# A change to a kernel

A Trainium2 kernel in raw Bass. Each change is traced through the code before it is run; then its result is given, and at the end why.

## The inputs

The reference program's inputs, by name, type and shape:

~~~text
x: float32 [1, 128, 256]
ctx_1024: float32 [1, 12544, 256]
mask_BxSxS2_bf0: bool [1, 128, 12544]
L0_xattn_Wq: float32 [256, 256]
L0_xattn_bq: float32 [256]
L0_xattn_Wk: float32 [256, 256]
L0_xattn_bk: float32 [256]
L0_xattn_Wv: float32 [256, 256]
L0_xattn_bv: float32 [256]
L0_attn_Wqvk: float32 [256, 768]
L0_attn_Wo: float32 [256, 256]
L0_ffn_w_gate: float32 [768, 256]
L0_ffn_w_up: float32 [768, 256]
L0_ffn_w_down: float32 [256, 768]
~~~

## The kernel

This version passes the check below. Parts that the changes do not touch are left out, as marked.

~~~python
import concourse.bass as bass
from concourse import mybir
from contextlib import ExitStack
H = 16
HD = 16
D = H * HD
Q = 128
SK = 12544
F = 768
P = 128
DC = D // P
KT = SK // P
T = 7
NB = KT // T
BK = T * P
HK = BK // 2
HT = H // DC
PR = H // 2
SLOTS = 3
STRIDE = SLOTS + 1
SR = 96
VW = HD + 1
TILE_ROWS = P // 4
NG = H // 2
PIECES = 4
UP = (6, 8)
GROUPS = [range(g + w * UP[0], g + UP[0] + w * UP[1]) for g in range(0, T * PR, sum(UP)) for w in range(2)]
UNITS = len(GROUPS)
SLOTS_P = 4
V_TILES = [range(t, min(t + 2, T)) for t in range(0, T, 2)]
NV = len(V_TILES)
PROJECTIONS = (("k", 0, 0), None, ("v", 0), None, ("k", 0, 1), None, ("v", 1), None,
               ("k", 1, 0), None, ("v", 2), None, ("k", 1, 1), None, ("v", 3), None)
ROOT_GUESS = 1597463007.0
LEAST = -3.0e38
MAGIC = 12582912.0
BIG = -float(2 ** 60)
BLOCK = 32
FT = F // P
FH = F // 2
LAG = NG // 2
PREPARE_SLOTS = (5, 3)
WARM_FIRST = 14
WARM = (15, 13, 8, 10, 14, 18, 6, 2)
def perceiver_layer(nc: bass.Bass, x_d, ctx_d, maskn_d, maskt_d, wqn_d, wqr_d, bqn_d, bqr_d, wk_d, bk_d, wv_d, bv_d,
# ... lines 46 to 48 left out
    ALU, ACT, AX = mybir.AluOpType, mybir.ActivationFunctionType, mybir.AxisListType
    k_hi_d = nc.dram_tensor("k_hi_scratch", [NB, DC, P, BK], f32, kind="Internal").ap()
    k_lo_d = nc.dram_tensor("k_lo_scratch", [NB, DC, P, BK], f32, kind="Internal").ap()
    v_d = nc.dram_tensor("v_scratch", [NB, P, T * H * VW], f32, kind="Internal").ap()
    with ExitStack() as stack_of_contexts:
        enter = stack_of_contexts.enter_context
        def sb(name, shape, dt=f32):
            return enter(nc.sbuf_tensor(name, shape, dt))
        def sem(name):
            return enter(nc.semaphore(name))
# ... lines 59 to 64 left out
        WN = 3 * DC * F
# ... lines 66 to 69 left out
        k_stack = sb("k_stack", [P, 2, PR, BK], f32r)
# ... lines 71 to 75 left out
        probs = [area[:, n * UP[0] * 2 * Q:(UP[0] + n * UP[1]) * 2 * Q] for area in (middle, late) for n in range(2)]
# ... lines 77 to 80 left out
        q_stack = sb("q_stack", [P, PR, 2, Q], f32r)
# ... lines 82 to 96 left out
        big_eye = sb("big_eye", [P, P], bf16)
        eye_b = sb("eye_b", [P, P], bf16)
        neg_max = sb("neg_max", [P, H], bf16)
        zeros_b = sb("zeros_b", [P, 512], bf16)
        ones_c = sb("ones_c", [P, 1])
        mask_b = sb("mask_b", [P, 2, BK], bf16)
# ... lines 103 to 119 left out
        ps_a = enter(nc.psum_tensor("ps_a", [P, 7, 512], f32))
        ps_k = enter(nc.psum_tensor("ps_k", [P, 512], f32))
        ps_v = ps_a[:, 6, :]
        UNIT_BANK = (0, UP[0] // 2)
        attended = ps_k[:, :]
        ps_x = ps_a[:, 4, :]
        turn_banks = (ps_v, ps_a[:, 5, :], ps_k[:, :], ps_a[:, 0, :])
        x_in, eye_in, wqn_in, bq_in, masks_in, rows_in = (
            sem(n) for n in ("x_in", "eye_in", "wqn_in", "bq_in", "masks_in", "rows_in"))
        wkv_in, bk_in, bv_in, mask_all_in, attn_w_in, ffn_w_in = (
            sem(n) for n in ("wkv_in", "bk_in", "bv_in", "mask_all_in", "attn_w_in", "ffn_w_in"))
        ctx_in = sem("ctx_in")
        mask_in = [sem(f"mask_in{i}") for i in range(2)]
        mask_t_in = [sem(f"mask_t_in{i}") for i in range(2)]
        hi_stored = [[sem(f"hi_stored{i}{m}") for m in range(DC)] for i in range(2)]
        lo_stored = [sem(f"lo_stored{m}") for m in range(DC)]
        v_stored = [sem(f"v_stored{i}") for i in range(2)]
        stack_in = [sem(f"stack_in{i}") for i in range(2)]
        v_back = [sem(f"v_back{i}") for i in range(2)]
        out_stored = sem("out_stored")
        consts_set, row_mask_clear, wq_spread = (sem(n) for n in ("consts_set", "row_mask_clear", "wq_spread"))
        ctx_hi_ready, ctx_split, w_split = sem("ctx_hi_ready"), sem("ctx_split"), sem("w_split")
        high_chunk, low_context = sem("high_chunk"), sem("low_context")
        max_copied, run_taken = sem("max_copied"), sem("run_taken")
        k_projected, v_projected, v_evacuated = (sem(n) for n in ("k_projected", "v_projected", "v_evacuated"))
        hi_ready, lo_ready = sem("hi_ready"), sem("lo_ready")
        max_scored, max_taken = sem("max_scored"), sem("max_taken")
        row_max_ready, max_rows_ready, max_rows_set = sem("row_max_ready"), sem("max_rows_ready"), sem("max_rows_set")
        scored, exp_done, prob_slots_free, sums_done = (
            sem(n) for n in ("scored", "exp_done", "prob_slots_free", "sums_done"))
        q_ready, q_projected, q_copied, q_spread = sem("q_ready"), sem("q_projected"), sem("q_copied"), sem("q_spread")
        normed, transposed, transposed_copied = sem("normed"), sem("transposed"), sem("transposed_copied")
        flag_asked, flag_summed, flag_ready = sem("flag_asked"), sem("flag_summed"), sem("flag_ready")
        sums_copied, sums_turned = sem("sums_copied"), sem("sums_turned")
        weights_ready = sem("weights_ready")
        q2_projected, k2_projected, v2_projected, q2_copied, k2_copied, v2_copied = (
            sem(n) for n in ("q2_projected", "k2_projected", "v2_projected", "q2_copied", "k2_copied", "v2_copied"))
        self_scored, self_shifted, self_exp, probs_turned, self_attended = (
            sem(n) for n in ("self_scored", "self_shifted", "self_exp", "probs_turned", "self_attended"))
# ... lines 159 to 177 left out
        sig = late[:, 2 * F:3 * F]
        qr = v_in[:, 0:PR * Q].rearrange("p (a q) -> p a q", a=PR)
        qh = v_in[:, PR * Q:2 * PR * Q].rearrange("p (a q) -> p a q", a=PR)
        hidden = late[:, 3 * F:4 * F]
        hidden_t = middle[:, 0:F].rearrange("p (t q) -> p t q", t=FT)
        def wq_rows(c, first, end):
            at, end = (c * PR + first) * P, (c * PR + end) * P
            return down_w[:, at:end] if at < FT * D else wq_rest[:, at - FT * D:end - FT * D]
        def group_heads(u):
            m, e, n = u // 4, u // 2 % 2, u % 2
            rows = ((2, 3), (0, 1)) if n == 0 else ((0, 1), (2, 3))
            return [[(j, m * HT + 2 * j + e) for j in part] for part in rows]
        def copied_rows(u):
            return running[:, 2 * (u ^ 1):2 * (u ^ 1) + 2, :]
        def pair_scores(u, w):
            bank = w * (2 + 2 * (u % 2))
            return ps_a[:, bank:bank + 2, 0:HK]
        def scored_in(slot):
            u = slot // 2
            return (1, u + LAG) if u < LAG else (0, u - LAG)
        block = enter(nc.Block())
        @block.sync
        def _(sp):
            sp.dma_start(x0[:], x_d).then_inc(x_in, 16)
            sp.dma_start(ctx_t, ctx_d[0]).then_inc(ctx_in, 16)
            sp.dma_start(w_kv[:, 0:DC * D], wk_d.rearrange("p c n -> p (c n)")).then_inc(wkv_in, 16)
            sp.dma_start(w_kv[:, DC * D:], wv_d.rearrange("p c n -> p (c n)")).then_inc(wkv_in, 16)
            sp.dma_start(eye[:], eye_d).then_inc(eye_in, 16)
            sp.dma_start(wqn[:], wqn_d).then_inc(wqn_in, 16)
            sp.dma_start(bqn[:], bqn_d).then_inc(bq_in, 16)
            sp.dma_start(head_mask[:], headmask_d).then_inc(masks_in, 16)
            sp.dma_start(causal[:], causal_d).then_inc(masks_in, 16)
            sp.dma_start(bk[:], bk_d).then_inc(bk_in, 16)
# ... lines 211 to 214 left out
            sp.wait_ge(row_mask_clear, 1)
            for slot in range(STRIDE):
                sp.dma_start(bqr[slot::STRIDE, :], bqr_d[0:2 * HD, :]).then_inc(rows_in, 16)
                if slot:
                    sp.dma_start(row_mask[slot::STRIDE, 0:2], pairmask_d[0:2 * HD, :]).then_inc(rows_in, 16)
            sp.dma_start(row_mask[SLOTS::STRIDE, 2:4], pairmask_d[0:2 * HD, :]).then_inc(rows_in, 16)
            sp.dma_start(bv[:], bv_d).then_inc(bv_in, 16)
            sp.dma_start(wqvk[:], wqvk_d).then_inc(attn_w_in, 16)
            sp.dma_start(wo[:], wo_d).then_inc(attn_w_in, 16)
            def load(s):
                sp.wait_ge(ctx_split, s * PIECES)
                sp.dma_start(ctx_t, ctx_d[s]).then_inc(ctx_in, 16)
            def store_keys(s, par, m):
                sp.wait_ge(hi_ready, (s * DC + m + 1) * 2)
                sp.dma_start(k_hi_d[s, m], k_hi[:, par, m, :].bitcast(f32)).then_inc(hi_stored[par][m], 16)
                sp.wait_ge(lo_ready, (s * DC + m + 1) * 2)
                sp.dma_start(k_lo_d[s, m], k_lo[:, m, :].bitcast(f32)).then_inc(lo_stored[m], 16)
            def store_values(s, par):
                sp.wait_ge(v_evacuated, s * NV + NV)
                sp.dma_start(v_d[s], v_new[:, par].rearrange("p t h w -> p (t h w)")).then_inc(v_stored[par], 16)
# ... lines 235 to 241 left out
            def load_keys(b, par):
                for m in range(DC):
                    for slot in range(1, STRIDE):
                        src = (k_lo_d if slot == 2 else k_hi_d)[b, m]
                        sp.dma_start(k_stack[slot::STRIDE, par, m * PR // 2:(m + 1) * PR // 2, :].bitcast(f32),
                                     src.rearrange("(p r) k -> r p k", r=2 * HD)).then_inc(stack_in[par], 16)
            def load_values(b, par):
                sp.dma_start(v_in[:, par * T * H * VW:(par + 1) * T * H * VW], v_d[b]).then_inc(v_back[par], 16)
            def wait_keys_stored(b):
                for m in range(DC):
                    sp.wait_ge(hi_stored[b][m], 16)
                    sp.wait_ge(lo_stored[m], 16 * (b + 1))
# ... lines 254 to 263 left out
            wait_keys_stored(1)
            sp.wait_ge(consts_set, 8)
            load_keys(1, 1)
            sp.wait_ge(v_stored[1], 16)
# ... lines 268 to 279 left out
            with sp.Fori(1, NB // 2) as i:
                for par in range(2):
                    b = i * 2 + par
                    sp.wait_ge(scored, (b - 1) * UNITS)
                    load_keys(b, par)
                    sp.wait_ge(prob_slots_free, (b - 1) * UNITS + SLOTS_P)
                    load_values(b, par)
            sp.wait_ge(out_stored, 16)
        @block.gpsimd
        def _(pool):
# ... lines 290 to 294 left out
            for n, (fill, value) in enumerate(fills[:-2]):
                nc.gpsimd.memset(fill, value).then_inc(consts_set, 1)
                pool.wait_ge(consts_set, n + 1)
            def split_context(s, par, first):
                for n in range(PIECES):
                    pool.wait_ge(ctx_hi_ready, s * PIECES + n + 1)
                    if not first:
                        pool.wait_ge(run_taken, (s - 2) * NG + LAG + n + 1)
                    c, half = n // 2, slice(n % 2 * HK, (n % 2 + 1) * HK)
                    nc.gpsimd.tensor_tensor(ctx_lo[:, par, c, half], ctx_t[:, c * BK:(c + 1) * BK][:, half],
                                            ctx_hi[:, par, c, half].bitcast(f32), ALU.subtract).then_inc(ctx_split, 1)
            def load_rows(s, par, first):
                if not first:
                    pool.wait_ge(mask_in[par], (s - par) * 8)
                    pool.wait_ge(max_scored, (s - 1) * NG)
                pool.dma_start(mask_b[:, par, :], maskn_d[s].bitcast(u8)).then_inc(mask_in[par], 16)
            pool.wait_ge(high_chunk, 1)
            nc.gpsimd.tensor_tensor(ctx_lo[:, 0, 0, :], ctx_t[:, 0:BK], ctx_hi[:, 0, 0, :].bitcast(f32),
                                    ALU.subtract).then_inc(ctx_split, PIECES)
            pool.wait_ge(ctx_split, PIECES)
            load_rows(0, 0, True)
            load_rows(1, 1, True)
            for n, (fill, value) in enumerate(fills[-2:]):
                nc.gpsimd.memset(fill, value).then_inc(consts_set, 1)
                pool.wait_ge(consts_set, len(fills) - 1 + n)
            split_context(1, 1, True)
            pool.wait_ge(q_copied, 1)
            for ab in range(2):
                nc.gpsimd.tensor_scalar(q_stack[:, :, ab, :], qr, row_mask[:, ab:ab + 1], 1.0, ALU.mult,
                                        ALU.mult).then_inc(q_spread, 1)
                nc.gpsimd.tensor_scalar(qh, qr, row_mask[:, 2 + ab:3 + ab], 1.0, ALU.mult, ALU.mult).then_inc(q_spread, 1)
                pool.wait_ge(q_spread, 4 * ab + 1)
                nc.gpsimd.tensor_scalar(q_stack[:, :, ab, :], q_stack[:, :, ab, :].bitcast(f32), row_mask[:, 4:5], 1.0,
                                        ALU.mult, ALU.mult).then_inc(q_spread, 1)
                pool.wait_ge(q_spread, 4 * ab + 3)
                nc.gpsimd.tensor_tensor(q_stack[:, :, ab, :], q_stack[:, :, ab, :].bitcast(f32), qh,
                                        ALU.add).then_inc(q_spread, 1)
                pool.wait_ge(q_spread, 4 * ab + 4)
            with pool.Fori(1, NB // 2) as i:
                split_context(i * 2, 0, False)
                load_rows(i * 2, 0, False)
                split_context(i * 2 + 1, 1, False)
                load_rows(i * 2 + 1, 1, False)
            pool.wait_ge(v_projected, NB * NV)
            pool.wait_ge(ctx_split, NB * PIECES)
            nc.gpsimd.memset(k_stack[SR:SR + 1, 1, :, :].bitcast(f32), 1.0).then_inc(consts_set, 1)
            pool.wait_ge(max_scored, NB * NG)
            for b in range(2):
                pool.wait_ge(mask_in[b], NB * 8)
                pool.dma_start(mask_b[:, b, :], maskt_d[b].bitcast(u8)).then_inc(mask_t_in[b], 16)
            with pool.Fori(1, NB // 2) as i:
                for par in range(2):
                    b = i * 2 + par
                    pool.wait_ge(mask_t_in[par], i * 16)
                    pool.wait_ge(scored, (b - 1) * UNITS)
                    pool.dma_start(mask_b[:, par, :], maskt_d[b].bitcast(u8)).then_inc(mask_t_in[par], 16)
        @block.scalar
        def _(act):
            def high_context(s, par):
                act.wait_ge(ctx_in, s * 16 + 16)
                nc.scalar.copy(ctx_hi[:, par].rearrange("p c k -> p (c k)"), ctx_t).then_inc(ctx_hi_ready, PIECES)
            def high_piece(s, par, n):
                c, half = n // 2, slice(n % 2 * HK, (n % 2 + 1) * HK)
                act.wait_ge(ctx_in, s * 16 + 16)
                nc.scalar.copy(ctx_hi[:, par, c, half], ctx_t[:, c * BK:(c + 1) * BK][:, half]).then_inc(ctx_hi_ready, 1)
            act.wait_ge(ctx_in, 16)
            nc.scalar.copy(ctx_hi[:, 0, 0, :], ctx_t[:, 0:BK]).then_inc(high_chunk, 1)
            nc.scalar.copy(ctx_hi[:, 0, 1, :], ctx_t[:, BK:2 * BK]).then_inc(ctx_hi_ready, PIECES)
            act.wait_ge(wqn_in, 16)
            for rows, pairs in ((wq_rows(0, 0, PR), wqn[:, 0, :]), (wq_rows(1, 0, PR // 2), wqn[:, 1, 0:D // 2]),
                                (wq_rows(1, PR // 2, PR), wqn[:, 1, D // 2:])):
                nc.scalar.copy(rows.rearrange("p (n s) -> p n s", s=STRIDE),
                               pairs.unsqueeze(2).to_broadcast([P, pairs.shape[1], STRIDE])).then_inc(wq_spread, 1)
            act.wait_ge(bk_in, 16)
            act.wait_ge(consts_set, 5)
            def evacuate_keys(s, par, m, n, first):
                act.wait_ge(k_projected, (s * DC + m) * 2 + n + 1)
                if not first and n == 0:
                    act.wait_ge(hi_stored[par][m], (s - par) * 8)
                nc.scalar.activation(k_hi[:, par, m, n * HK:(n + 1) * HK], ps_k[:, 0:HK], ACT.Identity,
                                     bias=bk[:, m:m + 1]).then_inc(hi_ready, 1)
            def evacuate_values(s, par, k):
                act.wait_ge(v_projected, s * NV + k + 1)
                tiles = V_TILES[k]
                nc.scalar.copy(v_new[:, par, tiles[0]:tiles[-1] + 1, :, 0:HD],
                               ps_v[:, 0:len(tiles) * D].rearrange("p (t h d) -> p t h d", t=len(tiles), h=H)
                               ).then_inc(v_evacuated, 1)
            def copy_scores(s, u):
                act.wait_ge(max_scored, s * NG + u + 1)
                if isinstance(s, int) and s == 0:
                    nc.scalar.copy(copied_rows(u), pair_scores(u, 0)).then_inc(run_taken, 1)
                else:
                    act.wait_ge(run_taken, s * NG + u - 1)
                    nc.scalar.copy(staged[:, u % 2], pair_scores(u, 0)).then_inc(max_copied, 1)
            def evacuate(s, par, first, last=False):
                if not first:
                    act.wait_ge(max_scored, (s - 1) * NG)
                    act.wait_ge(v_stored[par], (s - par) * 8)
                for slot, work in enumerate(PROJECTIONS):
                    if first and slot == PREPARE_SLOTS[par]:
                        if par == 1:
                            act.wait_ge(v_projected, s * NV)
                        high_context(s + 1, 1 - par)
                    if slot % 2:
                        continue
                    if work[0] == "v":
                        evacuate_values(s, par, work[1])
                    else:
                        evacuate_keys(s, par, work[1], work[2], first)
                    of_last, u = scored_in(slot)
                    if not (of_last and first and par == 0):
                        copy_scores(s - of_last, u)
                    if not first and not last and slot < 2 * PIECES:
                        if slot == 0:
                            act.wait_ge(v_projected, s * NV)
                        high_piece(s + 1, 1 - par, slot // 2)
            evacuate(0, 0, True)
            evacuate(1, 1, True)
            with act.Fori(1, NB // 2 - 1) as i:
                evacuate(i * 2, 0, False)
                evacuate(i * 2 + 1, 1, False)
            evacuate(NB - 2, 0, False)
            evacuate(NB - 1, 1, False, last=True)
            for u in range(LAG, NG):
                copy_scores(NB - 1, u)
            act.wait_ge(max_rows_ready, 1)
            act.wait_ge(q_spread, 8)
            nc.scalar.mul(q_stack[SR:SR + 1, 0:PR // 2, :, :].rearrange("p a b q -> p (a b q)"),
                          ps_a[SR:SR + 1, 0:2, :].rearrange("p a q -> p (a q)"), 1.0).then_inc(max_rows_set, 1)
            for par in range(2):
                act.wait_ge(v_stored[par], 16 * NB // 2)
            with act.Fori(0, NB // 2) as i:
                for u in range(2 * UNITS):
                    n = i * 2 * UNITS + u
                    act.wait_ge(scored, n + 1)
                    act.wait_ge(prob_slots_free, n + 1)
                    width = len(GROUPS[u % UNITS]) * 2 * Q
                    nc.scalar.activation(probs[u % SLOTS_P][:, 0:width],
                                         ps_a[:, UNIT_BANK[u % 2]:UNIT_BANK[u % 2] + UP[u % 2] // 2, :].rearrange("p a n -> p (a n)"),
                                         ACT.Exp).then_inc(exp_done, 1)
            act.wait_ge(k2_projected, 1)
            nc.scalar.copy(k2_t.rearrange("p m k -> p (m k)"), ps_v[:, 0:D]).then_inc(k2_copied, 1)
            act.wait_ge(v2_projected, 1)
            nc.scalar.copy(v2_sb[:, :, 0:HD], ps_k[:, D:2 * D].rearrange("p (h d) -> p h d", h=H)).then_inc(v2_copied, 1)
            def copy_odd(g):
                act.wait_ge(probs_turned, g + 1)
                nc.scalar.copy(s_probs_t[:, 4 * g:4 * g + 4, :].rearrange("p h q -> p (h q)"),
                               turn_banks[g]).then_inc(odd_copied, 1)
            for g in range(4):
                act.wait_ge(self_shifted, g + 1)
                if g % 2 == 0:
                    for k in range(4):
                        h = 4 * g + k
                        last = nc.scalar.activation(s_probs[:, h, :], ps_a[:, g, k * Q:(k + 1) * Q], ACT.Exp,
                                                    bias=block_max[:, 1, h:h + 1], scale=1.0 / D ** 0.5)
                else:
                    last = nc.scalar.activation(s_probs[:, 4 * g:4 * g + 4, :], s_probs[:, 4 * g:4 * g + 4, :], ACT.Exp,
                                                scale=1.0 / D ** 0.5)
# ... lines 453 to 473 left out
        def _(dve):
            steps = [0]
            def link(instruction):
                steps[0] += 1
                instruction.then_inc(dve_steps, 1)
                dve.wait_ge(dve_steps, steps[0])
            def layernorm(src):
                link(nc.vector.bn_stats(stats[:, 0:6], src))
                link(nc.vector.bn_aggr(stats[:, 8:10], stats[:, 0:6]))
                link(nc.vector.tensor_scalar(small[:, 0:1], stats[:, 9:10], 1e-5, None, ALU.add))
                nc.vector.tensor_scalar(small[:, 1:2], small[:, 0:1], -0.5, None, ALU.mult)
                link(nc.vector.tensor_scalar(small[:, 2:3].bitcast(i32), small[:, 0:1].bitcast(i32), -0.5, ROOT_GUESS,
                                             ALU.mult, ALU.add))
                for n in range(3):
                    y, better = small[:, 2 + n:3 + n], small[:, 3 + n:4 + n]
                    link(nc.vector.tensor_scalar(small[:, 6:7], y, y, small[:, 1:2], ALU.mult, ALU.mult))
                    link(nc.vector.tensor_scalar(better, small[:, 6:7], 1.5, y, ALU.add, ALU.mult))
                return nc.vector.tensor_scalar(xn[:], src, stats[:, 8:9], small[:, 5:6], ALU.subtract, ALU.mult)
            def copy_turned(nth, psum):
                dve.wait_ge(transposed, nth)
                nc.vector.tensor_copy(xt[:, :, :].rearrange("p c q -> p (c q)"), psum).then_inc(transposed_copied, 1)
# ... lines 495 to 508 left out
            def low_keys(s, par, m, n):
                half = slice(n * HK, (n + 1) * HK)
                dve.wait_ge(hi_ready, (s * DC + m) * 2 + n + 1)
                if n == 0 and not (isinstance(s, int) and s == 0):
                    dve.wait_ge(lo_stored[m], s * 16)
                nc.vector.scalar_tensor_tensor(k_lo[:, m, half], ps_k[:, 0:HK], bk[:, m:m + 1],
                                               k_hi[:, par, m, half].bitcast(f32), ALU.add,
                                               ALU.subtract).then_inc(lo_ready, 1)
# ... lines 517 to 531 left out
            dve.wait_ge(flag_summed, 1)
            nc.vector.tensor_scalar(flag_i[0:1, 0:1], ps_a[0:1, 5, 0:1], 0.0, None, ALU.is_gt).then_inc(flag_ready, 1)
            dve.wait_ge(eye_in, 16)
            nc.vector.tensor_scalar(big_eye[:], eye[:], BIG, None, ALU.mult)
# ... lines 536 to 546 left out
            def maximum(s, par, u):
                dve.wait_ge(max_scored, s * NG + u + 1)
                nc.vector.tensor_reduce(block_max[:, par, 2 * u:2 * u + 2], pair_scores(u, 1), AX.X, ALU.max).then_inc(max_taken, 1)
                if not (isinstance(s, int) and s == 0):
                    dve.wait_ge(max_copied, (s - 1) * NG + u + 1)
                    nc.vector.tensor_tensor(copied_rows(u), copied_rows(u), staged[:, u % 2], ALU.max).then_inc(run_taken, 1)
                if u == NG - 1:
                    dve.wait_ge(max_taken, s * NG + NG)
                    nc.vector.tensor_tensor(row_max[:], row_max[:], block_max[:, par, :], ALU.max).then_inc(row_max_ready, 1)
                    dve.wait_ge(row_max_ready, s + 1)
                    dve.wait_ge(run_taken, s * NG + NG)
            def step(s, par, slots=range(0, H, 2)):
                for slot in slots:
                    work = PROJECTIONS[slot]
                    if work[0] == "k":
                        low_keys(s, par, work[1], work[2])
                    of_last, u = scored_in(slot)
                    maximum(s - of_last, (1 - par) if of_last else par, u)
            step(0, 0, range(H - 2 * LAG, H, 2))
            step(1, 1)
            with dve.Fori(1, NB // 2) as i:
                step(i * 2, 0)
                step(i * 2 + 1, 1)
            for u in range(LAG, NG):
                maximum(NB - 1, 1, u)
            width = HK // 2
            while width >= HK // 8:
                link(nc.vector.tensor_tensor(running[:, :, 0:width], running[:, :, 0:width], running[:, :, width:2 * width],
                                             ALU.max))
                width //= 2
            link(nc.vector.tensor_reduce(run_max[:], running[:, :, 0:2 * width], AX.X, ALU.max))
            link(nc.vector.tensor_tensor(row_max[:], row_max[:], run_max[:], ALU.max))
            nc.vector.tensor_scalar(neg_max[:], row_max[:], -1.0, None, ALU.mult).then_inc(row_max_ready, 1)
            dve.wait_ge(max_rows_ready, 2)
            dve.wait_ge(q_spread, 8)
            nc.vector.tensor_scalar(q_stack[SR:SR + 1, PR // 2:PR, :, :].rearrange("p a b q -> p (a b q)"),
                                    ps_a[SR:SR + 1, 2:4, :].rearrange("p a q -> p (a q)"), 1.0, None,
                                    ALU.mult).then_inc(max_rows_set, 1)
            dve.wait_ge(ffn_w_in, 48)
            scale_b = w_scale[:, :].unsqueeze(2).to_broadcast([P, WN // BLOCK, BLOCK])
            rec_b = w_rec[:, :].unsqueeze(2).to_broadcast([P, WN // BLOCK, BLOCK])
            link(nc.vector.tensor_reduce(w_scale[:], w_blocks, AX.X, ALU.max, apply_absolute_value=True))
            link(nc.vector.tensor_scalar(w_scale[:], w_scale[:], 1.0 / 7.0, 1e-12, ALU.mult, ALU.max))
            link(nc.vector.reciprocal(w_rec[:], w_scale[:]))
            link(nc.vector.tensor_tensor(w_blocks, w_blocks, rec_b, ALU.mult))
            link(nc.vector.tensor_scalar(w_raw, w_raw, MAGIC, MAGIC, ALU.add, ALU.subtract))
            link(nc.vector.tensor_scalar(w_raw, w_raw, 7.0, -8.0, ALU.min, ALU.max))
            link(nc.vector.tensor_tensor(w_blocks, w_blocks, scale_b, ALU.mult))
            link(nc.vector.transpose(down_w[:], w_raw[:, 2 * DC * F:]))
            link(nc.vector.transpose(w_raw[:, 2 * DC * F:], w_raw[:, DC * F:2 * DC * F]))
            nc.vector.transpose(w_raw[:, DC * F:2 * DC * F], w_raw[:, 0:DC * F]).then_inc(weights_ready, 1)
            dve.wait_ge(bv_in, 16)
            link(nc.vector.tensor_tensor(x1[:], x0[:], bv[:], ALU.add))
# ... lines 600 to 604 left out
            link(nc.vector.tensor_tensor(xn[:, :].rearrange("p (h d) -> p h d", h=H), turned[:, :, 0:HD],
                                         stats[:, 0:H].unsqueeze(2).to_broadcast([P, H, HD]), ALU.mult))
            link(nc.vector.tensor_tensor(x1[:], x1[:], xn[:], ALU.add))
            layernorm(x1[:]).then_inc(normed, 1)
            copy_turned(2, ps_k[:, 0:D])
            nc.vector.memset(v2_sb[:, :, HD:VW], 1.0)
            for m in range(DC):
                dve.wait_ge(q2_projected, m + 1)
                nc.vector.tensor_tensor(
                    q2_pad[:, m * HT:(m + 1) * HT, :],
                    ps_a[:, 4 + m, 0:Q].unsqueeze(1).to_broadcast([P, HT, Q]),
                    head_mask[:, :].unsqueeze(2).to_broadcast([P, HT, Q]), ALU.mult).then_inc(q2_copied, 1)
            def copy_even(g):
                dve.wait_ge(probs_turned, g + 1)
                nc.vector.tensor_copy(s_probs_t[:, 4 * g:4 * g + 4, :].rearrange("p h q -> p (h q)"),
                                      turn_banks[g]).then_inc(even_copied, 1)
            for g in range(4):
# ... lines 622 to 624 left out
                if g % 2 == 0:
                    nc.vector.tensor_scalar(block_max[:, 1, 4 * g:4 * g + 4], block_max[:, 0, 4 * g:4 * g + 4],
                                            -1.0 / D ** 0.5, None, ALU.mult).then_inc(self_shifted, 1)
                    if g == 2:
                        copy_even(0)
# ... lines 630 to 637 left out
            nc.vector.tensor_tensor(xn[:, :].rearrange("p (h d) -> p h d", h=H), summed[:, :, 0:HD],
                                    stats[:, 0:H].unsqueeze(2).to_broadcast([P, H, HD]), ALU.mult).then_inc(wv_ready, 1)
            dve.wait_ge(wv_turned, 1)
            nc.vector.tensor_copy(xt[:, :, :].rearrange("p c q -> p (c q)"), ps_k[:, 0:D]).then_inc(wv_copied, 1)
            dve.wait_ge(wo_done, 1)
            link(nc.vector.tensor_tensor(x2[:], ps_x[:, 0:D], x1[:], ALU.add))
            def ask_peak(views):
                for n, view in enumerate(views):
                    last = nc.vector.tensor_reduce(peak[:, n:n + 1], view, AX.X, ALU.max, apply_absolute_value=True)
                last.then_inc(peak_ready, 1)
            def scales(nth, count, at):
                dve.wait_ge(peak_spread, nth)
                link(nc.vector.tensor_reduce(small[:, at:at + 1], ps_x[:, 0:count * P], AX.X, ALU.max))
                link(nc.vector.tensor_scalar(small[:, at:at + 1], small[:, at:at + 1], 1.0 / 32767.0, 1e-12,
                                             ALU.mult, ALU.max))
                return nc.vector.reciprocal(small[:, at + 1:at + 2], small[:, at:at + 1])
            def round_up_to_magic(dst, src, at):
                link(nc.vector.tensor_scalar(dst, src, small[:, at + 1:at + 2], MAGIC, ALU.mult, ALU.add))
                return nc.vector.tensor_scalar(dst, dst, MAGIC + 32767.0, MAGIC - 32768.0, ALU.min, ALU.max)
# ... lines 657 to 682 left out
            link(scales(4, 1, 8))
            nc.vector.tensor_scalar(small[:, 14:15], small[:, 8:9], small[:, 12:13], None, ALU.mult).then_inc(both_scales_ready, 1)
            link(round_up_to_magic(hidden, hidden, 8))
            dve.wait_ge(up_scaled, 1)
# ... lines 687 to 689 left out
            for n in range(2):
                half = hidden[:, n * FH:(n + 1) * FH]
                round_up_to_magic(half, half, 8).then_inc(o_ready, 1)
            dve.wait_ge(o_turned, 2)
            nc.vector.tensor_scalar(hidden_t[:, 3:6, :].rearrange("p t q -> p (t q)"), turn_banks[1][:, 0:3 * Q],
                                    MAGIC, None, ALU.subtract).then_inc(o1_copied, 1)
            dve.wait_ge(down_done, 1)
            nc.vector.scalar_tensor_tensor(x3[:], ps_k[:, 0:D], small[:, 8:9], x2[:], ALU.mult, ALU.add).then_inc(result_ready, 1)
        @block.tensor
        def _(pe):
            part_pairs = ((w_hi, ctx_hi), (w_hi, ctx_lo), (w_lo, ctx_hi))
            terms = [(w, part, c) for w, part in part_pairs for c in range(DC)]
            def project_keys(s, par, m, n):
                if not (isinstance(s, int) and s == 0 and m == 0 and n == 0):
                    pe.wait_ge(lo_ready, (s * DC + m) * 2 + n)
                for k, (w, part, c) in enumerate(terms):
                    last = nc.tensor.matmul(ps_k[:, 0:HK], w[:, 0, c, m * P:(m + 1) * P],
                                            part[:, par, c, n * HK:(n + 1) * HK], start=(k == 0), stop=(k == len(terms) - 1))
                last.then_inc(k_projected, 1)
            def project_values(s, par, k):
                if not (isinstance(s, int) and s == 0 and k == 0):
                    pe.wait_ge(v_evacuated, s * NV + k)
                for n, t in enumerate(V_TILES[k]):
                    for j, (w, part, c) in enumerate(terms):
                        last = nc.tensor.matmul(ps_v[:, n * D:(n + 1) * D], part[:, par, c, t * P:(t + 1) * P],
                                                w[:, 1, c, :], start=(j == 0), stop=(j == len(terms) - 1))
                last.then_inc(v_projected, 1)
            def project(s, par, slot):
                work = PROJECTIONS[slot]
                if work is None:
                    return
                if work[0] == "k":
                    project_keys(s, par, *work[1:])
                else:
                    project_values(s, par, work[1])
            def score_for_max(s, par, u, masked):
                m, n = u // 4, u % 2
                if u % LAG == 0:
# ... lines 728 to 749 left out
                last.then_inc(max_scored, 1)
            def keep_clock(bank, count):
                for _ in range(count):
                    nc.tensor.matmul(bank, zeros_b[:, 0:P], zeros_b[:], start=True, stop=True)
            pe.wait_ge(consts_set, 1)
            keep_clock(ps_v, WARM_FIRST)
            pe.wait_ge(normed, 1)
# ... lines 757 to 769 left out
            pe.wait_ge(low_context, 1)
            for slot in range(H - 2 * LAG):
                project(0, 0, slot)
            pe.wait_ge(wq_spread, 3)
            for a in range(PR):
                for c in range(DC):
                    last = nc.tensor.matmul(ps_a[:, 2 + a // 4, (a % 4) * Q:(a % 4 + 1) * Q], wq_rows(c, a, a + 1), xt[:, c, :],
                                            start=(c == 0), stop=(c == DC - 1))
            last.then_inc(q_projected, 1)
            pe.wait_ge(flag_asked, 1)
            nc.tensor.matmul(ps_a[0:1, 5, 0:1], flag_f[:], ones_c[:], start=True, stop=True).then_inc(flag_summed, 1)
            pe.wait_ge(flag_ready, 1)
            masked_flag = pe.value_load(flag_i[0:1, 0:1], min_val=0, max_val=1)
            def attend(masked):
                pe.wait_ge(q_ready, 1)
                pe.wait_ge(q_copied, 1)
                def slots(s, par, which):
                    for slot in which:
                        project(s, par, slot)
                        of_last, u = scored_in(slot)
                        score_for_max(s - of_last, (1 - par) if of_last else par, u, masked)
                def step(s, par):
                    pe.wait_ge(ctx_split, (s + 1) * PIECES)
                    slots(s, par, range(0, H, 2))
                slots(0, 0, range(H - 2 * LAG, H, 2))
                step(1, 1)
                with pe.Fori(1, NB // 2) as i:
                    step(i * 2, 0)
                    step(i * 2 + 1, 1)
                for u in range(LAG, NG):
                    score_for_max(NB - 1, 1, u, masked)
                pe.wait_ge(row_max_ready, NB + 1)
                columns = [head for u in range(NG) for _, head in group_heads(u)[1]]
                for h in range(H):
                    last = nc.tensor.matmul(ps_a[SR:SR + 1, h // 4, (h % 4) * Q:(h % 4 + 1) * Q], neg_max[:, columns.index(h):columns.index(h) + 1], eye_b[:],
                                            start=True, stop=True)
                    if h % HT == HT - 1:
                        last.then_inc(max_rows_ready, 1)
                pe.wait_ge(lo_ready, NB * DC * 2)
                nc.tensor.matmul(attended, zeros_b[:, 0:P], zeros_b[:], start=True, stop=True,
                                 skip_group_check=True).then_inc(prob_slots_free, SLOTS_P)
                pe.wait_ge(max_rows_set, 2)
                pe.wait_ge(v_evacuated, NB * NV)
                pe.wait_ge(q_spread, 8)
                pe.wait_ge(consts_set, 7)
                def score(b_par, u):
                    for k, g in enumerate(GROUPS[u]):
                        t, a = divmod(g, PR)
                        bank = UNIT_BANK[u % 2] + k // 2
                        last = nc.tensor.matmul(ps_a[:, bank, (k % 2) * 2 * Q:(k % 2 + 1) * 2 * Q],
                                                k_stack[:, b_par, a, t * P:(t + 1) * P],
                                                q_stack[:, a, :, :].rearrange("p b q -> p (b q)"),
                                                start=(k % 2 == 0), stop=(k % 2 == 1) and not masked, skip_group_check=True)
                        if masked and k % 2 == 1:
                            last = nc.tensor.matmul(ps_a[:, bank, :], big_eye[:],
                                                    mask_b[:, b_par, t * P:(t + 1) * P].unsqueeze(1).to_broadcast([P, 4, Q]),
                                                    start=False, stop=True, skip_group_check=True)
                    last.then_inc(scored, 1)
                def add_up(b_par, u, slot):
                    for k in range(2 * len(GROUPS[u])):
                        t, h = divmod(2 * GROUPS[u][0] + k, H)
                        j, c = h % 4, h // 4
                        last = nc.tensor.matmul(attended[32 * j:32 * j + VW, c * Q:(c + 1) * Q], v_ring[:, b_par, t, h, :],
                                                probs[slot][:, k * Q:(k + 1) * Q], start=False, stop=False,
                                                skip_group_check=True)
                    last.then_inc(prob_slots_free, 1)
                def arrive(b, par):
                    pe.wait_ge(stack_in[par], (b - par) * 48 + 96)
                    if masked:
                        pe.wait_ge(mask_t_in[par], (b - par) * 8 + 16)
                def two_blocks(i, final):
                    for u in range(0, 2 * UNITS, 2):
                        for w in (u, u + 1):
                            pe.wait_ge(exp_done, i * (2 * UNITS) + w + 1)
                            if not (final and u == 2 * UNITS - 2):
                                nxt = (w + 2) % (2 * UNITS)
                                if nxt == 0:
                                    arrive(i * 2 + 2, 0)
                                if nxt == UNITS:
                                    pe.wait_ge(consts_set, 8)
                                    arrive(i * 2 + 1, 1)
                                score(nxt // UNITS, nxt % UNITS)
                        if u % UNITS == 0:
                            pe.wait_ge(v_back[u // UNITS], i * 16 + 16)
                        for w in (u, u + 1):
                            add_up(w // UNITS, w % UNITS, w % SLOTS_P)
                arrive(0, 0)
                score(0, 0)
                score(0, 1)
                with pe.Fori(0, NB // 2 - 1) as i:
                    two_blocks(i, False)
                two_blocks(NB // 2 - 1, True)
            for masked in (False, True):
                with pe.If(masked_flag == int(masked)):
                    attend(masked)
            nc.tensor.matmul(ps_v[0:1, 0:1], zeros_b[:, 0:1], zeros_b[:, 0:1], start=True, stop=True).then_inc(sums_done, 1)
            pe.wait_ge(sums_copied, 1)
            for c in range(4):
                last = nc.tensor.transpose(ps_x[:, c * P:(c + 1) * P], sums_sb[:, c * P:(c + 1) * P], eye[:])
            last.then_inc(sums_turned, 1)
            def turn_rows(nth):
                pe.wait_ge(normed, nth)
                for c in range(DC):
                    last = nc.tensor.transpose(ps_k[:, c * Q:(c + 1) * Q], xn[:, c * P:(c + 1) * P], eye[:])
                last.then_inc(transposed, 1)
                pe.wait_ge(transposed_copied, nth)
            keep_clock(ps_v, WARM[0])
            turn_rows(2)
            pe.wait_ge(attn_w_in, 32)
            def project_rows(out, at):
                for c in range(DC):
                    last = nc.tensor.matmul(out, wqvk[:, c, at:at + P], xt[:, c, :], start=(c == 0), stop=(c == DC - 1))
                return last
            project_rows(ps_a[:, 4, 0:Q], 0).then_inc(q2_projected, 1)
            project_rows(ps_v[:, 0:Q], 2 * D)
            project_rows(ps_v[:, Q:2 * Q], 2 * D + P).then_inc(k2_projected, 1)
            project_rows(ps_a[:, 5, 0:Q], P).then_inc(q2_projected, 1)
            for c in range(DC):
                last = nc.tensor.matmul(ps_k[:, D:2 * D], xt[:, c, :], wqvk[:, c, D:2 * D], start=(c == 0), stop=(c == DC - 1))
            last.then_inc(v2_projected, 1)
            pe.wait_ge(k2_copied, 1)
            for g in range(4):
# ... lines 892 to 897 left out
                nc.tensor.matmul(ps_a[:, g, :], big_eye[:], causal_b[:, :].unsqueeze(1).to_broadcast([P, 4, Q]),
                                 start=False, stop=True, skip_group_check=True).then_inc(self_scored, 1)
            pe.wait_ge(v2_copied, 1)
            def turn_probs(g):
                pe.wait_ge(self_exp, g + 1)
                for k in range(4):
                    last = nc.tensor.transpose(turn_banks[g][:, k * P:(k + 1) * P], s_probs[:, 4 * g + k, :], eye[:])
                last.then_inc(probs_turned, 1)
            def attend_self(g):
                pe.wait_ge(odd_copied if g % 2 else even_copied, g // 2 + 1)
                for k in range(4):
                    h = 4 * g + k
                    last = nc.tensor.matmul(ps_x[:, h * VW:(h + 1) * VW], s_probs_t[:, h, :], v2_sb[:, h, :],
                                            start=True, stop=True, skip_group_check=True)
                return last
# ... lines 913 to 928 left out
            def spread_peaks(nth, count):
                pe.wait_ge(peak_ready, nth)
                for n in range(count):
                    last = nc.tensor.matmul(ps_x[:, n * P:(n + 1) * P], peak[:, n:n + 1].to_broadcast([P, P]), eye[:],
                                            start=True, stop=True)
                last.then_inc(peak_spread, 1)
# ... lines 935 to 960 left out
            for t in range(FT):
                if t % 3 == 0:
                    pe.wait_ge(o1_copied if t else o0_copied, 1)
                last = nc.tensor.matmul(ps_k[:, 0:D], hidden_t[:, t, :], down_wt[:, t, :], start=(t == 0), stop=(t == FT - 1))
            last.then_inc(down_done, 1)
def kernel(x, ctx_1024, mask_BxSxS2_bf0, L0_xattn_Wq, L0_xattn_bq, L0_xattn_Wk, L0_xattn_bk, L0_xattn_Wv, L0_xattn_bv,
# ... lines 967 to 970 left out
    def chunks(w):
        return np.ascontiguousarray(np.asarray(w).reshape(-1, P, np.asarray(w).shape[1]).transpose(1, 0, 2))
    def squares(w):
        n_out, n_in = np.asarray(w).shape
        w = np.asarray(w).reshape(n_out // 32, 32, n_in // P, P // 32, 32)
        return w.transpose(3, 1, 2, 0, 4).reshape(P, n_in // P * n_out)
    def words(a):
        return np.ascontiguousarray(a).view(np.int32)
# ... lines 979 to 1006 left out
    for name, a in arrays.items():
        a = np.ascontiguousarray(a)
        inputs[f"in_{name}"] = a
        args.append(nc.dram_tensor(f"in_{name}", a.shape, mybir.dt.from_np(a.dtype), kind="ExternalInput").ap())
    out = nc.dram_tensor("out", (Q, D), mybir.dt.float32, kind="ExternalOutput").ap()
# ... lines 1012 to 1015 left out
~~~

## The check

Each version is built for the chip and then run in the instruction-level simulator with its race detector on. The run must end, and the outputs must be finite and agree with the reference within bounds. A version can fail by a data race, a semaphore race, a deadlock, NaN or inf, wrong values, a read of memory that it has not written, or a refusal by the build. The simulator fills memory that was never written with NaN and refuses most reads of bytes that still belong to an earlier tile.

## Change 1, to the kernel above

~~~diff
--- before.py
+++ after.py
@@ -21,6 +21,8 @@
 SR = 96
 VW = HD + 1
 TILE_ROWS = P // 4
+PAIR_ROWS = P // 2
+MAX_ROWS = (32, 96)
 NG = H // 2
 PIECES = 4
 UP = (6, 8)
@@ -140,6 +142,7 @@
         consts_set, row_mask_clear, wq_spread = (sem(n) for n in ("consts_set", "row_mask_clear", "wq_spread"))
         ctx_hi_ready, ctx_split, w_split = sem("ctx_hi_ready"), sem("ctx_split"), sem("w_split")
         high_chunk, low_context = sem("high_chunk"), sem("low_context")
+        shared_scored = sem("shared_scored")
         max_copied, run_taken = sem("max_copied"), sem("run_taken")
         k_projected, v_projected, v_evacuated = (sem(n) for n in ("k_projected", "v_projected", "v_evacuated"))
         hi_ready, lo_ready = sem("hi_ready"), sem("lo_ready")
@@ -192,6 +195,16 @@
         def pair_scores(u, w):
             bank = w * (2 + 2 * (u % 2))
             return ps_a[:, bank:bank + 2, 0:HK]
+        def cell(u, k, ab):
+            if UP[u % 2] == 8:
+                return 2 * ab + k // 4, k % 4
+            if ab == 0:
+                return (1, k) if k < 2 else (0, k - 2)
+            return (2, k) if k < 4 else (1, k - 2)
+        def max_rows(ab):
+            row = MAX_ROWS[ab]
+            return (q_stack[row:row + 1, :, ab, :],
+                    ps_a[row:row + 1, 0:4, :].rearrange("p n (a b q) -> p (n a) b q", a=2, b=2)[:, :, ab, :])
         def scored_in(slot):
             u = slot // 2
             return (1, u + LAG) if u < LAG else (0, u - LAG)
@@ -337,7 +350,7 @@
                 load_rows(i * 2 + 1, 1, False)
             pool.wait_ge(v_projected, NB * NV)
             pool.wait_ge(ctx_split, NB * PIECES)
-            nc.gpsimd.memset(k_stack[SR:SR + 1, 1, :, :].bitcast(f32), 1.0).then_inc(consts_set, 1)
+            nc.gpsimd.memset(k_stack[:, 1, :, :].bitcast(f32), 1.0).then_inc(consts_set, 1)
             pool.wait_ge(max_scored, NB * NG)
             for b in range(2):
                 pool.wait_ge(mask_in[b], NB * 8)
@@ -417,10 +430,9 @@
             evacuate(NB - 1, 1, False, last=True)
             for u in range(LAG, NG):
                 copy_scores(NB - 1, u)
-            act.wait_ge(max_rows_ready, 1)
+            act.wait_ge(max_rows_ready, 2)
             act.wait_ge(q_spread, 8)
-            nc.scalar.mul(q_stack[SR:SR + 1, 0:PR // 2, :, :].rearrange("p a b q -> p (a b q)"),
-                          ps_a[SR:SR + 1, 0:2, :].rearrange("p a q -> p (a q)"), 1.0).then_inc(max_rows_set, 1)
+            nc.scalar.mul(*max_rows(0), 1.0).then_inc(max_rows_set, 1)
             for par in range(2):
                 act.wait_ge(v_stored[par], 16 * NB // 2)
             with act.Fori(0, NB // 2) as i:
@@ -579,9 +591,7 @@
             nc.vector.tensor_scalar(neg_max[:], row_max[:], -1.0, None, ALU.mult).then_inc(row_max_ready, 1)
             dve.wait_ge(max_rows_ready, 2)
             dve.wait_ge(q_spread, 8)
-            nc.vector.tensor_scalar(q_stack[SR:SR + 1, PR // 2:PR, :, :].rearrange("p a b q -> p (a b q)"),
-                                    ps_a[SR:SR + 1, 2:4, :].rearrange("p a q -> p (a q)"), 1.0, None,
-                                    ALU.mult).then_inc(max_rows_set, 1)
+            nc.vector.tensor_scalar(*max_rows(1), 1.0, None, ALU.mult).then_inc(max_rows_set, 1)
             dve.wait_ge(ffn_w_in, 48)
             scale_b = w_scale[:, :].unsqueeze(2).to_broadcast([P, WN // BLOCK, BLOCK])
             rec_b = w_rec[:, :].unsqueeze(2).to_broadcast([P, WN // BLOCK, BLOCK])
@@ -801,7 +811,7 @@
                 pe.wait_ge(row_max_ready, NB + 1)
                 columns = [head for u in range(NG) for _, head in group_heads(u)[1]]
                 for h in range(H):
-                    last = nc.tensor.matmul(ps_a[SR:SR + 1, h // 4, (h % 4) * Q:(h % 4 + 1) * Q], neg_max[:, columns.index(h):columns.index(h) + 1], eye_b[:],
+                    last = nc.tensor.matmul(ps_a[MAX_ROWS[h % 2]:MAX_ROWS[h % 2] + 1, h // 4, (h % 4) * Q:(h % 4 + 1) * Q], neg_max[:, columns.index(h):columns.index(h) + 1], eye_b[:],
                                             start=True, stop=True)
                     if h % HT == HT - 1:
                         last.then_inc(max_rows_ready, 1)
@@ -812,25 +822,35 @@
                 pe.wait_ge(v_evacuated, NB * NV)
                 pe.wait_ge(q_spread, 8)
                 pe.wait_ge(consts_set, 7)
-                def score(b_par, u):
+                def score(b_par, u, shared):
+                    base = UNIT_BANK[u % 2]
+                    if masked:
+                        places = [(cell(u, k, ab), g // PR) for k, g in enumerate(GROUPS[u]) for ab in range(2)]
+                        for (bank, at), t in places:
+                            nc.tensor.matmul(ps_a[:, base + bank, at * Q:(at + 1) * Q], big_eye[:],
+                                             mask_b[:, b_par, t * P:(t + 1) * P], start=(at == 0), stop=False,
+                                             skip_group_check=True)
                     for k, g in enumerate(GROUPS[u]):
                         t, a = divmod(g, PR)
-                        bank = UNIT_BANK[u % 2] + k // 2
-                        last = nc.tensor.matmul(ps_a[:, bank, (k % 2) * 2 * Q:(k % 2 + 1) * 2 * Q],
-                                                k_stack[:, b_par, a, t * P:(t + 1) * P],
-                                                q_stack[:, a, :, :].rearrange("p b q -> p (b q)"),
-                                                start=(k % 2 == 0), stop=(k % 2 == 1) and not masked, skip_group_check=True)
-                        if masked and k % 2 == 1:
-                            last = nc.tensor.matmul(ps_a[:, bank, :], big_eye[:],
-                                                    mask_b[:, b_par, t * P:(t + 1) * P].unsqueeze(1).to_broadcast([P, 4, Q]),
-                                                    start=False, stop=True, skip_group_check=True)
+                        for ab in range(2):
+                            bank, at = cell(u, k, ab)
+                            if UP[u % 2] == 6 and (k, ab) == (4, 1):
+                                pe.wait_ge(shared_scored, shared)
+                            half = slice(ab * PAIR_ROWS, (ab + 1) * PAIR_ROWS)
+                            last = nc.tensor.matmul(ps_a[:, base + bank, at * Q:(at + 1) * Q],
+                                                    k_stack[half, b_par, a, t * P:(t + 1) * P], q_stack[half, a, ab, :],
+                                                    start=not masked, stop=True, skip_group_check=True)
+                            if UP[u % 2] == 6 and (k, ab) == (1, 0):
+                                last.then_inc(shared_scored, 1)
                     last.then_inc(scored, 1)
                 def add_up(b_par, u, slot):
                     for k in range(2 * len(GROUPS[u])):
                         t, h = divmod(2 * GROUPS[u][0] + k, H)
                         j, c = h % 4, h // 4
+                        bank, at = cell(u, k // 2, k % 2)
+                        col = bank * 4 + at
                         last = nc.tensor.matmul(attended[32 * j:32 * j + VW, c * Q:(c + 1) * Q], v_ring[:, b_par, t, h, :],
-                                                probs[slot][:, k * Q:(k + 1) * Q], start=False, stop=False,
+                                                probs[slot][:, col * Q:(col + 1) * Q], start=False, stop=False,
                                                 skip_group_check=True)
                     last.then_inc(prob_slots_free, 1)
                 def arrive(b, par):
@@ -848,14 +868,14 @@
                                 if nxt == UNITS:
                                     pe.wait_ge(consts_set, 8)
                                     arrive(i * 2 + 1, 1)
-                                score(nxt // UNITS, nxt % UNITS)
+                                score(nxt // UNITS, nxt % UNITS, i * UNITS + w // 2 + 2)
                         if u % UNITS == 0:
                             pe.wait_ge(v_back[u // UNITS], i * 16 + 16)
                         for w in (u, u + 1):
                             add_up(w // UNITS, w % UNITS, w % SLOTS_P)
                 arrive(0, 0)
-                score(0, 0)
-                score(0, 1)
+                score(0, 0, 1)
+                score(0, 1, 1)
                 with pe.Fori(0, NB // 2 - 1) as i:
                     two_blocks(i, False)
                 two_blocks(NB // 2 - 1, True)
~~~

### Trace

1. Hunks in order.
- Constants `PAIR_ROWS = 64`, `MAX_ROWS = (32, 96)`.
- A new semaphore `shared_scored`.
- `cell(u, k, ab)` gives a (bank, quarter) for each head of a unit. `max_rows(ab)` gives one row of `q_stack` and one row of `ps_a` banks 0-3.
- The gpsimd memset of `k_stack` parity 1 covers all 128 partitions instead of row 96.
- ACT waits for `max_rows_ready` 2 and writes row 32, `ab` 0. DVE writes row 96, `ab` 1.
- The PE max-row matmuls target partition 32 or 96 by `h % 2`.
- `score` issues 64-row matmuls, one per head. The mask matmuls come first, with a `shared_scored` increment and wait.
- `add_up` reads `probs` at permuted columns.
- Calls of `score` carry a third argument.

2. Does splitting the contraction keep each head's sum? `load_keys` writes `k_stack[slot::STRIDE]` with 32 rows per pair, so the partition is 4r+slot. Rows r 0-15 are the first head (partitions 0-63) and r 16-31 the second (64-127). `half` is 0:64 for `ab` 0 and 64:128 for `ab` 1. The dropped half was multiplied by `q_stack` entries masked by `pairmask`, whose contents are not printed. HD = 16 and the earlier per-`ab` multiplication fit zeros there. Both operands start at the same partition, 0 or 64, which are legal row tile positions in the Trainium skill's TensorE page. The sum is kept.

3. Which slot-0 row carries the maximum? Row 32 = 4·8+0 lies in half 0 and row 96 = 4·24+0 in half 1. Slot-0 rows of `row_mask[:, 0:2]` get no DMA (`if slot:`), and columns 2:4 get only slot 3. `row_mask_clear` precedes those loads, so the other slot-0 rows of `q_stack` are 0. A 1.0 in every slot-0 row of `k_stack` then adds only the max row.

4. Who writes `k_stack` row 32? For parity 1 it is the new memset, on all partitions, after `v_projected` NB·NV and `ctx_split` NB·PIECES. `load_keys(1, 1)` waits for `consts_set` 8, so the DMA follows the memset. The PE also waits for 8 before scoring parity 1. The old one-row memset spanned the same columns, so buffers sharing those bytes across all partitions had the same order. The final `v_projected` comes from slot 14, behind every key projection in PE order. For parity 0 the writer is in the `fills`, which are left out. The old matmul read all 128 rows of parity 0, and its slot-0 rows get no DMA, so some fill must cover them. Whether it puts 1.0 in row 32 cannot be read off. The count is consistent: the wait on `len(fills) - 1` = 6 gives seven fills, and the PE waits for 7. This stays an open risk.

5. Max row layout. Head h goes to bank h//4, quarter h%4. `(n a) b q` with a=2, b=2 gives pair index 2·(h//4)+(h%4)//2 = h//2 and b = h%2. Head 5: bank 1, quarter 1, pair 2, b 1, row 96. `max_rows(1)` selects it. Both sides are [1, 8, 128]. The n stride of 512 is twice the a stride of 256, so the merge is valid. n·a = 8 = PR.

6. Order around it. `max_rows_ready` rises at h = 7 and 15. ACT now waits for 2, since its row spans four banks, and DVE waits for 2 as before. Head 14's write to row 32 is covered by the increment on head 15, because the TensorE page states that matmuls complete in program order. Do ACT and DVE collide, both reading banks 0-3? Rows 32 and 96 are quadrants 1 and 3. The PSUM page reports that different quadrants of one bank run clean, while a checker working by bank alone would object. The PE meanwhile writes only `attended` in `ps_k`, then waits for `max_rows_set` 2. The two `q_stack` writes touch different partitions, and both wait for `q_spread` 8.

7. Do two row tiles write one PSUM bank together? The skill says unordered writes from different row tiles of one tiling mode to one bank × quadrant collide. Odd unit (8 pairs, base 3): `ab` 0 takes banks 3-4, `ab` 1 banks 5-6, so none is shared. Even unit (6 pairs, base 0): `ab` 0 has k 0,1 in bank 1 quarters 0,1, and k 2-5 in bank 0. `ab` 1 has k 0-3 in bank 2, and k 4,5 in bank 1 quarters 2,3. Only bank 1 is shared. `then_inc(shared_scored, 1)` sits on (1,0), the last tile-0 write there. The wait stands before (4,1), the first tile-64 write there. The increment is on the matmul itself, so it marks completion. This closes the shared bank.

8. Counts of `shared_scored`. The first `score(0, 0, 1)` raises it to 1 and waits for 1. `score(0, 1, 1)` is odd and uses neither. In the loop at i=0, w=0: nxt 2, second even unit, value 0+0+2 = 2. At w=14, nxt 0: value 9, the ninth even unit. At i=1, w=0: 8+0+2 = 10, the tenth. At i=6, w=12: 48+6+2 = 56, and the total is 7·8 = 56 since w=14 is skipped. Each increment is issued before its own wait on the same queue, so no deadlock follows. No other instruction increments it. Only one `If` branch runs.

9. Reuse across units. Before `score` of unit w+2, `exp_done` w+1 has been waited for. It follows ACT's `scored` wait, whose increment is on the unit's last matmul (5,1) or (7,1). Program-order completion covers the tile-0 matmuls before it.

10. Flags. Unmasked: each cell is one matmul with `start=True, stop=True`. Clearing the bank's bits leaves other cells' data, and nothing accumulates. Masked: does `start=(at == 0)` come first in every bank? Even unit: bank 1 at (0,0), bank 2 at (0,1), bank 0 at (2,0), all quarter 0 and first. Odd unit: banks 0 and 2 at k=0, banks 1 and 3 at k=4, all first. Later quarters overwrite on clear bits, and the score matmul with `start=False` then adds. `t = g // PR` matches the score's tile.

11. Can the full-row mask matmul overlap a tile-64 score in the same bank? The mask matmul occupies all row groups, so it shares rows with each later matmul. The last even-unit mask write is bank 1, while the first tile-64 score goes to bank 2. The skill's measured collision is for row tiles of one tiling mode, and it does not say how a full-row matmul beside a half-row one behaves. No fault is shown.

12. Exp and `add_up`. Even width 6·256 = 1536 covers three banks, and the 12 cells fill columns 0-11 once each. Odd width 2048 covers 16 cells. In `add_up`, k=9 of an even unit: `cell(u, 4, 1)` = (1, 2), col 6, exactly where (4,1) was scored. The head is h = 2·(g%8)+ab as before. `u` is taken modulo UNITS = 8, which keeps parity.

13. Operands. `nc.scalar.mul(*max_rows(0), 1.0)` and the DVE call keep their argument order. The moving width falls from 256 to 128, within the limits. Single-row outputs at partitions 32 and 96 are legal column positions.

14. Weighing. The riskiest new access is the tile-64 write into shared bank 1. It is closed by `pe.wait_ge(shared_scored, shared)` with the counts of step 8. What remains is the unseen parity 0 fill of row 32 and a bank-only view of the ACT/DVE reads, neither of them a shown fault. A wrong fill would give wrong values or overflow. The forecast is a pass.

Verdict before the run: it passes the check (chance of passing: 80 in 100).

### Result

The version passed the check. It also gave the right result on a Trainium2 chip.

## Why change 1 passed

A near version failed with a data race:

~~~text
PsumBankConflict: PSUM bank conflict (core 0): PE WRITE(ps_a) and the earlier PE WRITE(ps_a) both use PSUM bank 0, partitions 0-31, and nothing orders them: the earlier instruction is PE instruction #1427 and engine PE is only synchronized with PE instructions through #1425. PSUM collision: two Tensor Engine matmuls from different row tiles (stationary operands at SBUF partitions 0 and 64, tiling mode 64x128) write the same PSUM bank quadrant (partitions 0-127 and 0-127) without ordering. The PE array runs different row tiles of one tiling mode concurrently; on trn2 this is NRT error 1004 (PSUM_COLLISION) at 4 or more fp32 columns per matmul and silently wrong sums at 1-2 columns.
[cut]
~~~

From that version to this one:

~~~diff
--- before.py
+++ after.py
@@ -143,4 +143,5 @@
         ctx_hi_ready, ctx_split, w_split = sem("ctx_hi_ready"), sem("ctx_split"), sem("w_split")
         high_chunk, low_context = sem("high_chunk"), sem("low_context")
+        shared_scored = sem("shared_scored")
         max_copied, run_taken = sem("max_copied"), sem("run_taken")
         k_projected, v_projected, v_evacuated = (sem(n) for n in ("k_projected", "v_projected", "v_evacuated"))
@@ -196,6 +197,9 @@
             return ps_a[:, bank:bank + 2, 0:HK]
         def cell(u, k, ab):
-            banks = UP[u % 2] // 2
-            return (k + 2 * ab) % banks, 2 * ab + k // banks
+            if UP[u % 2] == 8:
+                return 2 * ab + k // 4, k % 4
+            if ab == 0:
+                return (1, k) if k < 2 else (0, k - 2)
+            return (2, k) if k < 4 else (1, k - 2)
         def max_rows(ab):
             row = MAX_ROWS[ab]
@@ -819,5 +823,5 @@
                 pe.wait_ge(q_spread, 8)
                 pe.wait_ge(consts_set, 7)
-                def score(b_par, u):
+                def score(b_par, u, shared):
                     base = UNIT_BANK[u % 2]
                     if masked:
@@ -831,8 +835,12 @@
                         for ab in range(2):
                             bank, at = cell(u, k, ab)
+                            if UP[u % 2] == 6 and (k, ab) == (4, 1):
+                                pe.wait_ge(shared_scored, shared)
                             half = slice(ab * PAIR_ROWS, (ab + 1) * PAIR_ROWS)
                             last = nc.tensor.matmul(ps_a[:, base + bank, at * Q:(at + 1) * Q],
                                                     k_stack[half, b_par, a, t * P:(t + 1) * P], q_stack[half, a, ab, :],
                                                     start=not masked, stop=True, skip_group_check=True)
+                            if UP[u % 2] == 6 and (k, ab) == (1, 0):
+                                last.then_inc(shared_scored, 1)
                     last.then_inc(scored, 1)
                 def add_up(b_par, u, slot):
@@ -861,5 +869,5 @@
                                     pe.wait_ge(consts_set, 8)
                                     arrive(i * 2 + 1, 1)
-                                score(nxt // UNITS, nxt % UNITS)
+                                score(nxt // UNITS, nxt % UNITS, i * UNITS + w // 2 + 2)
                         if u % UNITS == 0:
                             pe.wait_ge(v_back[u // UNITS], i * 16 + 16)
@@ -867,6 +875,6 @@
                             add_up(w // UNITS, w % UNITS, w % SLOTS_P)
                 arrive(0, 0)
-                score(0, 0)
-                score(0, 1)
+                score(0, 0, 1)
+                score(0, 1, 1)
                 with pe.Fori(0, NB // 2 - 1) as i:
                     two_blocks(i, False)
~~~

The rule comes from the PSUM page of the Trainium skill and the message: two PE matmuls from different row tiles of one tiling mode must not write one bank quadrant unordered. The weakest place is the six-pair unit, whose 12 cells fill three banks, so tile 0 and tile 64 must share one.

The passing `cell` confines sharing to bank 1. (0,0) and (1,0) write quarters 0 and 1. (4,1) and (5,1) write quarters 2 and 3. `last.then_inc(shared_scored, 1)` sits on (1,0), and `pe.wait_ge(shared_scored, shared)` stands before (4,1). PE matmuls complete in program order, so (0,0) is covered too. Values run 1, 2, 9, 10 and finally 56, matching one increment per even unit. In the eight-pair unit the tiles use disjoint banks.

The near version used `(k + 2 * ab) % banks` with no wait. In the even unit, (0,0) from partitions 0-63 lands in bank 0, and (1,1) from partitions 64-127 lands there three matmuls later. The message reports bank 0 and start partitions 0 and 64. It prints no id for the later write, so this pair is likely. Its four-bank units shared banks as well. Message and skill page agree that the collision is error 1004 on trn2. The passing version also gave the right result on a chip.

The trace in hindsight. The forecast was right. Step 7 decided it: only bank 1 is shared, with the increment on (1,0) and the wait before (4,1). Step 8's counts recompute: 1, 2, 9, 10 and 56, with 4 even units in each of 14 blocks. Step 4 left the parity 0 fill of row 32 open and inferred seven fills; steps 2 and 3 assumed the contents of `pairmask` and the clearing of `row_mask`. Those rested on left-out lines. The chip result supports them for the inputs run. The pass in the check also answers the doubt of step 6 about ACT and DVE reading the same banks in quadrants 1 and 3. Step 11's full-row mask matmuls are settled only if the tested input took the masked branch, which is not printed.

To carry over. When a full-row matmul is split into row tiles, list the bank of every cell per tile. Wherever two tiles of one tiling mode share a bank quadrant, look for a wait that covers the last write of one tile, or an explicit drain, before the first write of the other.
